# A change to a kernel

A Trainium2 kernel in raw Bass. Each change is traced through the code before it is run; then its result is given, and at the end why.

## The inputs

From the reference program:

~~~python
kernel_name = 'mk_prb_d2_jaxref_r8_e4f409'
~~~

The reference program's inputs, by name, type and shape:

~~~text
L0_attn_x: float32 [16, 512, 128]
L0_attn_Wq: float32 [128, 128]
L0_attn_Wk: float32 [128, 128]
L0_attn_Wv: float32 [128, 128]
L0_attn_Wo: float32 [128, 128]
L0_attn_W_down_kv: float32 [128, 32]
L0_attn_W_up_k: float32 [32, 128]
L0_attn_W_up_v: float32 [32, 128]
L0_ffn_g1: float32 [128]
L0_ffn_w_qkv: float32 [128, 384]
L0_ffn_w_o: float32 [128, 128]
L0_ffn_g2: float32 [128]
L0_ffn_w_router: float32 [128, 8]
L0_ffn_w1: float32 [8, 128, 256]
L0_ffn_w2: float32 [8, 256, 128]
L1_attn_w_qkv: float32 [128, 3072]
L1_attn_w_out: float32 [1024, 128]
L1_attn_ln_g: float32 [128]
L1_attn_ln_b: float32 [128]
L1_attn_mem_beta: float32 [1, 16, 1, 1]
L1_ffn_weight: float32 [128, 128]
L1_ffn_bias: float32 [128]
~~~

## The kernel

This version passes the check below. Parts that the changes do not touch are left out, as marked.

~~~python
from contextlib import ExitStack
import numpy as np
import concourse.bass as bass
from concourse import mybir
F32 = mybir.dt.float32
BF16 = mybir.dt.bfloat16
I32 = mybir.dt.int32
U32 = mybir.dt.uint32
ALU = mybir.AluOpType
ACT = mybir.ActivationFunctionType
AX = mybir.AxisListType
P = 128
# ... lines 13 to 27 left out
def clear(nc, sems):
    nums = sorted(s.num for s in sems)
# ... lines 30 to 34 left out
def fold_weights(nc, c, W):
    with ExitStack() as ctx:
        sb = lambda n, s, d=F32: ctx.enter_context(nc.sbuf_tensor(n, s, d))
        sem = lambda n: ctx.enter_context(nc.semaphore(n))
# ... lines 39 to 94 left out
def front(nc, c, W, nb, K=2):
    with ExitStack() as ctx:
# ... lines 97 to 113 left out
        x_in, stats, factors, normed, v_step, p_step = (sem(n) for n in "x_in stats factors normed v_step p_step".split())
        turned, turned_cp, pa, qa_cp, ka_cp, va_cp = (sem(n) for n in "turned turned_cp pa qa_cp ka_cp va_cp".split())
        pb, roped_ps, roped, vb_cp, squared, normsq, nmax = (sem(n) for n in "pb roped_ps roped vb_cp squared normsq nmax".split())
        part1, rest1, part2, part3, stored, ones_set = (sem(n) for n in "part1 rest1 part2 part3 stored ones_set".split())
# ... lines 118 to 122 left out
        with nc.Fori(0, nb // K) as i:
            clear(nc, sems)
            with nc.Block() as block:
                @block.sync
                def _(sp):
                    for k in range(K):
                        sp.dma_start(x[:, k], c["x"][bass.ds(i * K + k, 1)].rearrange("o (c p) d -> p (o c) d", p=P)).then_inc(x_in, 16)
                    n = 0
                    for k in range(K):
                        sp.wait_ge(normed, k + 1)
                        sp.dma_start(c["xn_d"][bass.ds(i * K + k, 1)].rearrange("o (c p) d -> p (o c) d", p=P), xn[:, k]).then_inc(stored, 16)
                        n += 1
                    for k in range(K):
                        for a in range(2):
                            sp.wait_ge((va_cp, vb_cp)[a], k + 1)
                            sp.dma_start(c["v_d"][bass.ds((i * K + k) * 2 + a, 1)].rearrange("o p f -> p (o f)"),
                                         v[:, k, a].rearrange("p c f -> p (c f)")).then_inc(stored, 16)
                            n += 1
                    for k in range(K):
                        for t in range(4):
                            sp.wait_ge(part3, 4 * k + t + 1)
                            dst = c["parts_d"][bass.ds((i * K + k) * 4 + t, 1)].rearrange("o s p f -> p (o s) f")
                            sp.dma_start(dst[:, 0:3], parts[:, k, t]).then_inc(stored, 16)
                            n += 1
                            if t % 2 == 0:
                                sp.dma_start(dst[:, 3:5], parts[:, k, t, 0:2]).then_inc(stored, 16)
                                n += 1
                    sp.wait_ge(stored, 16 * n)
                @block.gpsimd
                def _(pool):
# ... lines 153 to 168 left out
                    def split(k, t):
                        pool.wait_ge(part1, 4 * k + t + 1)
                        pool.tensor_tensor(res[:, k, t], qk[:, k, t], parts[:, k, t, 0], ALU.subtract).then_inc(rest1, 1)
                        pool.wait_ge(part2, 4 * k + t + 1)
                        pool.tensor_tensor(parts[:, k, t, 2], res[:, k, t], parts[:, k, t, 1], ALU.subtract).then_inc(part3, 1)
                    for k in range(K):
# ... lines 175 to 179 left out
                        split(k, 0)
                        split(k, 1)
# ... lines 182 to 184 left out
                        split(k, 2)
                        split(k, 3)
# ... lines 187 to 248 left out
                def _(dve):
# ... lines 250 to 282 left out
                    for k in range(K):
                        dve.wait_ge(normsq, k + 1)
                        for t in range(2):
                            ins = dve.tensor_reduce(W["nmax"][:, bass.ds(i * (2 * K) + 2 * k + t, 1)], ps[0:H, 4 * k + 2 + t, :], AX.X, ALU.max)
                        ins.then_inc(nmax, 1)
                    dve.wait_ge(nmax, K)
def attend(nc, c, W, nb):
    with ExitStack() as ctx:
# ... lines 291 to 309 left out
        on = sb("on", [P, KB, 2, NC, D])
# ... lines 311 to 314 left out
        v_in, filled, read_v, read_a, exped = (sem(n) for n in "v_in filled read_v read_a exped".split())
        pv, ot_cp, job, job_read, m_ready = (sem(n) for n in "pv ot_cp job job_read m_ready".split())
        m_in = [sem(f"m_in{n}") for n in range(4 * KB)]
        stored, v_step, p_step = (sem(n) for n in "stored v_step p_step".split())
# ... lines 319 to 338 left out
        for G, e in enumerate(groups):
# ... lines 340 to 345 left out
        for n, what in sorted(wishes, key=lambda w: w[0]):
# ... lines 347 to 363 left out
        with nc.Fori(0, nb // KB) as i:
            clear(nc, sems)
            with nc.Block() as block:
                @block.sync
                def _(sp):
                    def operand(dst, bb, t, rot, h0, nh, sem_):
                        src = c["parts_d"][bass.ds((i * KB + bb) * 4 + t, 1)][:, rot:rot + 3]
# ... lines 371 to 402 left out
                    for a in range(2 * KB):
                        sp.dma_start(v[:, a // 2, a % 2].rearrange("p c f -> p (c f)"),
                                     c["v_d"][bass.ds(i * (2 * KB) + a, 1)].rearrange("o p f -> p (o f)")).then_inc(v_in, 16)
# ... lines 406 to 410 left out
                    for _, load, n in sorted(steps, key=lambda w: w[0]):
                        load(n)
                    for bb in range(KB):
                        for a in range(2):
                            last = max(n for n, j in enumerate(jobs) if j[0] == "OT" and j[2][:2] == ("AT"[a], bb))
                            sp.wait_ge(job_read, last + 1)
                            sp.dma_start(c["on_d"][bass.ds((i * KB + bb) * 2 + a, 1)].rearrange("o p f -> p (o f)"),
                                         on[:, bb, a].rearrange("p c f -> p (c f)")).then_inc(stored, 16)
                    sp.wait_ge(stored, 16 * 2 * KB)
# ... lines 420 to 582 left out
def tail(nc, c, W, nb, K=2):
    with ExitStack() as ctx:
# ... lines 585 to 590 left out
        on, onT = sb("on", [P, K, 2, NC, D]), sb("onT", [P, K, 2, S])
# ... lines 592 to 596 left out
        on_t, on_cp, outp, h_sum, x1d, stats, factors, xfd, xft, xfc = (
            sem(n) for n in "on_t on_cp outp h_sum x1d stats factors xfd xft xfc".split())
        hdone, logit, lsub, lexp, probd, stored, v_step, p_step = (sem(n) for n in "hdone logit lsub lexp probd stored v_step p_step".split())
        flat = lambda ap: ap.rearrange("p c d -> p (c d)")
        with nc.Fori(0, nb // K) as i:
            clear(nc, sems)
            with nc.Block() as block:
                @block.sync
                def _(sp):
                    seq = lambda t, k: t[bass.ds(i * K + k, 1)].rearrange("o (c p) d -> p (o c) d", p=P)
                    for k in range(K):
                        for a in range(2):
                            sp.dma_start(flat(on[:, k, a]), c["on_d"][bass.ds((i * K + k) * 2 + a, 1)].rearrange("o p f -> p (o f)")).then_inc(loaded[k], 16)
                        sp.dma_start(x[:, k], seq(c["x"], k)).then_inc(loaded[k], 16)
                        sp.dma_start(xn[:, k], seq(c["xn_d"], k)).then_inc(loaded[k], 16)
                    for k in range(K):
                        sp.wait_ge(x1d, k + 1)
                        sp.dma_start(seq(c["x1_d"], k), x1[:, k]).then_inc(stored, 16)
                        sp.wait_ge(hdone, k + 1)
                        sp.dma_start(seq(c["h_d"], k), hs[:, k]).then_inc(stored, 16)
                    for k in range(K):
                        sp.wait_ge(xfd, k + 1)
                        sp.dma_start(seq(c["xf_d"], k), xf[:, k]).then_inc(stored, 16)
                    for k in range(K):
                        sp.wait_ge(probd, k + 1)
                        sp.dma_start(c["pr_d"][:, bass.ds(i * K + k, 1)].rearrange("p o c e -> p (o c) e"), pr[:, k]).then_inc(stored, 16)
                    sp.wait_ge(stored, 64 * K)
# ... lines 624 to 730 left out
def attend_any(nc, c, W, nb):
    with ExitStack() as ctx:
# ... lines 733 to 746 left out
        on, onT = sb("on", [P, NC, D]), sb("onT", [P, S])
        ps = ctx.enter_context(nc.psum_tensor("an_ps", [P, 8, 512], F32))
        x_in, turned, turned_cp, proj, k_cp, qv_cp, masked = (sem(n) for n in "x_in turned turned_cp proj k_cp qv_cp masked".split())
        scored, clipped, reduced, maxed, exped = (sem(n) for n in "scored clipped reduced maxed exped".split())
        transposed, evacuated, pv, ot_cp, ot_t = (sem(n) for n in "transposed evacuated pv ot_cp ot_t".split())
        zeroed, inverted, weighed, on_t, on_cp, projo, based, added, stored = (
            sem(n) for n in "zeroed inverted weighed on_t on_cp projo based added stored".split())
        S0, TP0, OT, OTT, M0, M1 = 0, 2, 4, 5, 6, 7
        LAST = UNITS + 14
        def wait(eng, s, n):
            if n > 0:
                eng.wait_ge(s, n)
        with nc.Fori(0, nb) as i:
            clear(nc, sems)
            with nc.Block() as block:
                @block.sync
                def _(sp):
                    seq = lambda t: t[bass.ds(i, 1)].rearrange("o (c p) d -> p (o c) d", p=P)
                    for dst, src in ((xn, "xn_d"), (x, "x"), (x1, "x1_d")):
                        sp.dma_start(dst[:], seq(c[src])).then_inc(x_in, 16)
                    sp.wait_ge(added, 1)
                    sp.dma_start(seq(c["h_d"]), hs[:]).then_inc(stored, 16)
                    sp.wait_ge(stored, 16)
# ... lines 770 to 888 left out
def route(nc, c, W, R):
    with ExitStack() as ctx:
        sb = lambda n, s, d=F32: ctx.enter_context(nc.sbuf_tensor("rt_" + n, s, d))
        sem = lambda n: ctx.enter_context(nc.semaphore(n))
# ... lines 893 to 900 left out
        ones, before = sb("ones", [P, P]), sb("before", [P, P])
# ... lines 902 to 910 left out
        pt = sb("pt", [P, 2, 2], BF16)
# ... lines 912 to 934 left out
        def _(dve):
# ... lines 936 to 988 left out
            with dve.Fori(0, NT // 2) as i:
                for b in range(2):
                    dve.wait_ge(placed, i * 2 + 1)
                    dve.tensor_copy(pt[:, b], ptid[:, bass.ds(i * 2 + b, 1)].rearrange("p a b -> p (a b)"))
                    dve.tensor_tensor(onehot[:, b].rearrange("p (e s) -> p e s", e=E), slots[:],
                                      pos[:, :, bass.ds(i * 2 + b, 1)].broadcast_to([P, E, CAP]), ALU.is_equal).then_inc(hot, 1)
# ... lines 995 to 1002 left out
        def _(pe):
# ... lines 1004 to 1011 left out
            with pe.Fori(0, NT // 2) as i:
                for b in range(2):
                    pe.wait_ge(hot, i * 2 + b + 1)
                    for m in range(3):
                        w = min(512, E * CAP - 512 * m)
                        ins = pe.matmul(ps[0:2, 3 + m, 0:w], pt[:, b], onehot[:, b, 512 * m:512 * m + w],
# ... lines 1018 to 1023 left out
def experts(nc, c, W, R):
    with ExitStack() as ctx:
        sb = lambda n, s, d=F32: ctx.enter_context(nc.sbuf_tensor("ex_" + n, s, d))
        sem = lambda n: ctx.enter_context(nc.semaphore(n))
# ... lines 1028 to 1043 left out
        def _(pool):
            for m in range(2 * E):
                pool.indirect_dma_start(xe[0:HALF, m, :], None, c["xf_d"].rearrange("b s d -> (b s) d"),
                                        bass.IndirectOffsetOnAxis(rows[0:HALF, m, 0:1], 0)).then_inc(fetched[m // 2], 16)
                pool.indirect_dma_start(ge[0:HALF, m, :], None, c["gate_d"],
                                        bass.IndirectOffsetOnAxis(rows[0:HALF, m, 1:2], 0)).then_inc(fetched[m // 2], 16)
            for m in range(2 * E):
# ... lines 1051 to 1053 left out
                pool.indirect_dma_start(c["h_d"].rearrange("b s d -> (b s) d"),
                                        bass.IndirectOffsetOnAxis(rows[0:HALF, m, 0:1], 0), ye[0:HALF, m, :], None,
# ... lines 1056 to 1058 left out
        def _(pe):
            for e in range(E):
                b = e % 2
                pe.wait_ge(fetched[e], 64)
                if e >= 2:
                    pe.wait_ge(turned_cp, e - 1)
                for k in range(2):
                    ins = pe.transpose(ps[:, b, k * HALF:(k + 1) * HALF], xe[0:HALF, 2 * e + k, :], W["ident"][0:HALF, 0:HALF])
                ins.then_inc(turned, 1)
                pe.wait_ge(turned_cp, e + 1)
                pe.wait_ge(s_in, 32)
                if e >= 2:
                    pe.wait_ge(relued, e - 1)
                for f in range(2):
                    ins = pe.matmul(ps[:, 2 + b, f * CAP:(f + 1) * CAP], w1[:, e, f * P:(f + 1) * P], xeT[:, b], start=True, stop=True)
                ins.then_inc(hidden, 1)
                pe.wait_ge(relued, e + 1)
                if e >= 2:
                    pe.wait_ge(scaled, e - 1)
                for k in range(2):
                    for f in range(2):
                        ins = pe.matmul(ps[0:HALF, 4 + b, k * D:(k + 1) * D], hT[:, b, f, k * HALF:(k + 1) * HALF], w2[:, e, f, :],
                                        start=(f == 0), stop=(f == 1))
                ins.then_inc(out, 1)
        @block.scalar
        def _(act):
            for e in range(E):
                b = e % 2
                act.wait_ge(turned, e + 1)
                act.copy(xeT[:, b], ps[:, b, 0:CAP]).then_inc(turned_cp, 1)
                act.wait_ge(hidden, e + 1)
                act.activation(hT[:, b].rearrange("p f s -> p (f s)"), ps[:, 2 + b, 0:2 * CAP], ACT.Relu).then_inc(relued, 1)
        @block.vector
        def _(dve):
            for e in range(E):
                dve.wait_ge(out, e + 1)
                for k in range(2):
                    m = 2 * e + k
                    ins = dve.tensor_scalar(ye[0:HALF, m, :], ps[0:HALF, 4 + e % 2, k * D:(k + 1) * D], ge[0:HALF, m, e:e + 1], None, ALU.mult)
# ... lines 1098 to 1104 stand in the diff
QMAX = 448.0
Q_ROUND = 1.5 * 2.0 ** 20
Q_LEAST = 2.0 ** -6
def quantize(dve, link, dst, src, scale, tmp, mag):
    link(dve.tensor_scalar(tmp, src, scale, None, ALU.mult))
    link(dve.tensor_scalar(mag.bitcast(I32), tmp.bitcast(I32), 0x7F800000, None, ALU.bitwise_and))
    link(dve.tensor_scalar(mag, mag, Q_LEAST, Q_ROUND, ALU.max, ALU.mult))
    link(dve.tensor_tensor(tmp, tmp, mag, ALU.add))
    return dve.tensor_tensor(dst, tmp, mag, ALU.subtract)
def scale_factors(nc, c, V):
    with ExitStack() as ctx:
        sb = lambda n, s, d=F32: ctx.enter_context(nc.sbuf_tensor("sf_" + n, s, d))
        sem = lambda n: ctx.enter_context(nc.semaphore(n))
        NL = 4
        h = sb("h", [P, 2, NT // NL, D])
        st, mv = sb("st", [P, NT // NL, 6]), sb("mv", [P, NT // NL, 2])
        ve, rstd = sb("ve", [P, NT // NL]), sb("rstd", [P, NT // NL])
        half = sb("half", [P, NT // NL])
        lohi, am = sb("lohi", [P, 2, NT // NL]), sb("am", [P, NL, 2])
        top = sb("top", [P, 2])
        row, mrow, srow = sb("row", [2, P]), sb("mrow", [2, 1]), sb("srow", [2, 1])
        dia = sb("dia", [2, 2])
        ones2 = sb("ones2", [2, P])
        w, wT, tmp, mag = sb("w", [P, D]), sb("wT", [P, D]), sb("tmp", [P, D]), sb("mag", [P, D])
        beta = sb("beta", [P, H])
        ps = ctx.enter_context(nc.psum_tensor("sf_ps", [P, 8, 512], F32))
        s_w, s_h = sem("sf_w"), [sem("sf_h0"), sem("sf_h1")]
        step, stat, fact, used = sem("sf_step"), sem("sf_stat"), sem("sf_fact"), sem("sf_used")
        pe_s, act_s, halves = sem("sf_pe"), sem("sf_act"), sem("sf_halves")
        loads = [(V["wqkv"][:], c["w1qkv"]), (V["wout"][:], c["wout"].rearrange("(j p) d -> p j d", p=P)),
                 (V["g"][:], c["ln_g"]), (V["b"][:], c["ln_b"]), (V["bias"][:], c["bias"]), (beta[:], c["beta"]),
                 (V["ident"][:], c["ident"]), (V["cos"][:], c["cos1"]), (V["sin"][:], c["sin1"]), (V["mask"][:], c["mask1"]),
                 (w[:], c["wffn"])]
        block = ctx.enter_context(nc.Block())
        h_all = c["h_d"].rearrange("b (k p) d -> p (b k) d", p=P)
        K = NT // NL
        @block.sync
        def _(sp):
            for n in range(NL):
# ... lines 1144 to 1207 left out
            dve.wait_ge(act_s, 1)
            link(dve.tensor_scalar(V["beta"][:], V["beta"][:], 1.0, None, ALU.add))
            link(dve.reciprocal(V["beta"][:], V["beta"][:]))
            link(dve.tensor_scalar(V["rest"][:], V["beta"][:], -1.0, 1.0, ALU.mult, ALU.add))
            dve.wait_ge(pe_s, 2)
            link(dve.tensor_reduce(mrow[:], ps[0:2, 1, 0:P], AX.X, ALU.max))
            link(dve.tensor_scalar(mrow[:], mrow[:], 1e-12, None, ALU.max))
            link(dve.reciprocal(srow[:], mrow[:]))
            link(dve.tensor_scalar(srow[:], srow[:], QMAX, None, ALU.mult))
            dve.tensor_scalar(dia[:], V["ident"][0:2, 0:2], srow[:, 0:1], None, ALU.mult).then_inc(used, 1)
            dve.wait_ge(pe_s, 3)
            link(dve.tensor_copy(V["qs"][:, 0:2], ps[:, 2, 0:2]))
            link(dve.reciprocal(V["qs"][:, 2:4], V["qs"][:, 0:2]))
            link(dve.tensor_tensor(V["qs"][:, 4:5], V["qs"][:, 2:3], V["qs"][:, 3:4], ALU.mult))
            link(quantize(dve, link, V["wq"][:], wT[:], V["qs"][:, 1:2], tmp[:], mag[:]))
def scan(nc, c, V, out, nseg):
    with ExitStack() as ctx:
        sb = lambda n, s, d=F32: ctx.enter_context(nc.sbuf_tensor("sc_" + n, s, d))
        sems = []
        def sem(n):
            sems.append(ctx.enter_context(nc.semaphore("sc_" + n)))
            return sems[-1]
        ht, xn, xnn = sb("ht", [P, 2, BG, D]), sb("xn", [P, BG, D]), sb("xnn", [P, BG, D])
        y, hb = sb("y", [P, 2, BG, D]), sb("hb", [P, 2, BG, D])
        st, mv, sc = sb("st", [P, BG, 6]), sb("mv", [P, BG, 2]), sb("sc", [P, 4, BG])
        tq, mq, xq = sb("tq", [P, BG, D]), sb("mq", [P, BG, D]), sb("xq", [P, BG, D], BF16)
        xT, xqT = sb("xT", [P, 2, S]), sb("xqT", [P, 2, S], BF16)
        uu = V["uu"]
        sig = [sb("sq", [P, 4, S]), sb("sk", [P, 4, S])]
        skN = sb("skN", [P, 4, BG, P])
        ol = sb("ol", [P, 4, BG, 2, DH])
        ee, relu = sb("ee", [P, 2, S]), sb("relu", [P, 2, S])
        ra, rb = sb("ra", [P, 2, S]), sb("rb", [P, 2, S])
        rot = [sb("qr", [P, 2, S]), sb("kr", [P, 2, S])]
        GH = 2 * BG
        ss, pT = sb("ss", [P, 2, GH, SEG]), sb("pT", [P, 4, GH, SEG])
        mx, sm = sb("mx", [P, GH]), sb("sm", [P, 4, GH])
        rk, rq = sb("rk", [P, GH]), sb("rq", [P, GH])
        t1, t2 = sb("t1", [P, 2, GH, DH]), sb("t2", [P, 2, GH, DH])
# ... lines 1247 to 1253 stand in the diff
        def wait(eng, name, n):
            if n > 0:
                eng.wait_ge(G[name], n)
        flat = lambda ap: ap.rearrange("p g d -> p (g d)")
        by_pos = lambda ap: ap.rearrange("p (n i) -> p n i", i=SEG)
        table = lambda name, q: V[name][:, q].unsqueeze(1).broadcast_to([P, S // SEG, SEG])
        def linker(eng):
            count = [0]
            def link(ins):
                count[0] += 1
                ins.then_inc(G["step"], 1)
                eng.wait_ge(G["step"], count[0])
            return link
        def load(sp, seg, j):
            for f in range(B1):
                sp.dma_start(ht[32 * f:32 * f + 32, j % 2], h_seg[f, bass.ds(seg, 1)].rearrange("o i g d -> (o i) g d")).then_inc(G[f"h_in{j % 2}"], 16)
        def wait_h(eng, j):
            wait(eng, f"h_in{j % 2}", 64 * max(1, (j + 1) // 2))
        def moments(dve, link, j, n, k):
            src = (ht[:, j % 2], xn)[k]
            if k == 0:
                wait_h(dve, j)
            else:
                wait(dve, "xn_d", n)
            for g in range(BG):
                ins = dve.bn_stats(st[:, g], src[:, g])
            link(ins)
            for g in range(BG):
                ins = dve.bn_aggr(mv[:, g], st[:, g])
            link(ins)
            dve.tensor_scalar(sc[:, 2 * k], mv[:, :, 1], 1e-5, None, ALU.add).then_inc(G["stat"], 1)
        def root(pool, n, k):
            wait(pool, "stat", 2 * (n - 1) + k + 1)
            pool.tensor_tensor(sc[:, 2 * k + 1], sc[:, 2 * k], V["mhalf"][:, 0:BG], ALU.pow).then_inc(G["fact"], 1)
        def normalize(dve, j, n, k):
            dst, src = (xn, xnn)[k], (ht[:, j % 2], xn)[k]
            wait(dve, "fact", 2 * (n - 1) + k + 1)
            wait(dve, "xt", n - 1)
            for g in range(BG):
                ins = dve.tensor_scalar(dst[:, g], src[:, g], mv[:, g, 0:1], sc[:, 2 * k + 1, g:g + 1], ALU.subtract, ALU.mult)
            ins.then_inc(G[("xn_d", "xnn_d")[k]], 1)
        def add_bias(pool, j):
            wait_h(pool, j)
            pool.tensor_tensor(hb[:, j % 2], ht[:, j % 2], V["bias"][:].unsqueeze(1).broadcast_to([P, BG, D]), ALU.add).then_inc(G["hb_d"], 1)
# ... lines 1298 to 1316 left out
        def prepare(seg):
            with nc.Block() as block:
                @block.sync
                def _(sp):
                    load(sp, seg, 0)
                @block.vector
                def _(dve):
                    link = linker(dve)
                    for k in range(2):
                        moments(dve, link, 0, 1, k)
                        normalize(dve, 0, 1, k)
                    round_fp8(dve, link, 1)
                @block.gpsimd
                def _(pool):
                    for k in range(2):
                        root(pool, 1, k)
                    add_bias(pool, 0)
                @block.tensor
                def _(pe):
                    turn_x(pe, 0, 1)
                    turn_xq(pe, 1, 1)
                @block.scalar
                def _(act):
                    take_x(act, 0, 0, 1)
                    take_xq(act, 1, 0, 1)
        PT = PER * PAIRS
        STEPS = PT + 4
        inside = lambda p: 0 <= p < PT
        starts = range(0, PT, PAIRS)
        def turn(seg, more):
            readied = {j: PAIRS * (j - 1) for j in range(1, PER + (1 if more else 0))}
            at_step = lambda s, off: [j for j, first in readied.items() if s == first + off]
            users, freed = {}, []
            def user(key, name, count):
                users[key] = len(freed)
                freed.append((name, count))
            for s in range(STEPS):
                if s < PT:
                    user(("q", s), "rp", 2 * s + 1)
                    user(("v", s), "v_c", s + 1)
                    user(("k", s), "rp", 2 * s + 2)
                for j in at_step(s, 5):
# ... lines 1359 to 1366 stand in the diff
                    wait(pe, *freed[users[key] - 2])
# ... lines 1368 to 1388 stand in the diff
                        p, which = divmod(n, 2)
                        wait(pool, "mn", n + 1)
                        wait(pool, "qr_s", p - 3)
                        wait(pool, "skt", p - 3)
                        pool.tensor_tensor(sig[which][:, p % 4], ee[:, n % 2], relu[:, n % 2], ALU.add).then_inc(G["sg"], 1)
                        wait(pool, "rp", n + 1)
                        pool.tensor_tensor(by_pos(rb[:, n % 2]), by_pos(rb[:, n % 2]), table("sin", which), ALU.mult).then_inc(G["sn"], 1)
                        wait(pool, "sn", n + 1)
                        wait(pool, "sS", p - 1)
                        pool.tensor_tensor(rot[which][:, p % 2], ra[:, n % 2], rb[:, n % 2], ALU.add).then_inc(G["add_d"], 1)
                    for s in range(STEPS):
                        p = s - 2
                        if s < PT:
                            features(2 * s)
                        if inside(p):
                            new = uu[:, p % PAIRS, :, :, 0:DH]
                            wait(pool, "kd", p + 1)
                            wait(pool, "pvd", p + 1)
                            pool.tensor_tensor(new, new, t1[:, p % 2].rearrange("p (g h) d -> p g h d", h=2), ALU.subtract).then_inc(G["ud"], 1)
                        if s < PT:
                            features(2 * s + 1)
                        if inside(p):
                            wait(pool, "qd", p + 1)
                            wait(pool, "old", p + 1)
                            o = ol[:, p % 4].rearrange("p g h d -> p (g h d)")
                            pool.tensor_tensor(o, o, t2[:, p % 2].rearrange("p c d -> p (c d)"), ALU.add).then_inc(G["od"], 1)
                        for j in at_step(s, 1):
                            root(pool, j, 0)
                        for j in at_step(s, 3):
                            root(pool, j, 1)
                            wait(pool, "ffn_c", j - 1)
                            add_bias(pool, j)
                @block.tensor
                def _(pe):
                    def project(n):
                        p, which = divmod(n, 2)
                        free_bank(pe, "qk"[which], p)
                        col = 1024 * which + p % PAIRS * P
                        pe.matmul(ps[:, bank_of("qk"[which], p), :], V["wqkv"][:, col:col + P], xT[:, p // PAIRS % 2], start=True, stop=True).then_inc(G["pj"], 1)
                    def values(p):
                        free_bank(pe, "v", p)
                        col = 2048 + p % PAIRS * P
                        for g in range(BG):
                            ins = pe.matmul(ps[:, bank_of("v", p), g * P:(g + 1) * P], xT[:, p // PAIRS % 2, g * P:(g + 1) * P], V["wqkv"][:, col:col + P],
                                            start=True, stop=True)
                        ins.then_inc(G["vp"], 1)
                    def recall(p, which, done):
                        for g in range(BG):
                            for f in range(B1):
                                at_ = g * P + 32 * f
                                ins = pe.matmul(ps[32 * f:32 * f + 32, 2 + g // 2, (g % 2) * 2 * VE:(g % 2 + 1) * 2 * VE],
                                                sig[which][:, p % 4, at_:at_ + 32], V["mem"][:, p % PAIRS, 4 * g + f, :], start=True, stop=True)
                        ins.then_inc(G[done], 1)
                    def update(p, fs):
                        for f in fs:
                            for g in range(BG):
                                for hh in range(2):
                                    ins = pe.matmul(ps[64 * hh:64 * hh + 64, 4 + f % 2, g * VE:(g + 1) * VE],
                                                    skN[32 * f:32 * f + 32, p % 4, g, 64 * hh:64 * hh + 64],
                                                    uu[32 * f:32 * f + 32, p % PAIRS, g, hh, :], start=True, stop=True)
                        ins.then_inc(G["up"], 1)
                    for s in range(STEPS):
                        if s < PT:
                            if s in starts:
                                wait(pe, "xt_c", s // PAIRS)
# ... lines 1454 to 1456 left out
                        if inside(p):
                            wait(pe, "sg", 2 * p + 2)
                            wait(pe, "v_c", p + 1)
                            wait(pe, "qd", p)
                            wait(pe, "mu", 2 * (p - PAIRS + 1))
                            recall(p, 1, "kr_s")
                            wait(pe, "pt", p + 1)
                            wait(pe, "skc", p + 1)
                            wait(pe, "otc", p - 1)
                            for g in range(BG):
                                for hh in range(2):
                                    for f in range(B1):
                                        ch = 2 * g + hh
                                        ins = pe.matmul(ps[32 * f:32 * f + 32, 6, ch * DH:(ch + 1) * DH], pT[32 * f:32 * f + 32, p % 4, ch, :],
                                                        uu[32 * f:32 * f + 32, p % PAIRS, g, hh, 0:DH], start=True, stop=True)
                            ins.then_inc(G["pvd"], 1)
                        p = s - 1
                        if inside(p):
                            wait(pe, "add_d", 2 * p + 2)
                            wait(pe, "mu", 2 * (s - 3))
# ... lines 1477 to 1487 left out
                        if inside(p):
                            wait(pe, "kd", p + 1)
                            recall(p, 0, "qr_s")
                        p = s - 1
                        if inside(p):
                            wait(pe, "sg", 2 * p + 2)
                            wait(pe, "old", p)
                            for g in range(BG):
                                ins = pe.transpose(ps[:, 6, g * P:(g + 1) * P], sig[1][:, p % 4, g * P:(g + 1) * P], V["ident"][:])
                            ins.then_inc(G["skt"], 1)
                        p = s - 3
                        if inside(p):
                            wait(pe, "ud", p + 1)
                            wait(pe, "skc", p + 1)
                            wait(pe, "smask", min(s, PT))
                            wait(pe, "mu", 2 * p)
                            update(p, (0, 1))
                            wait(pe, "od", p + 1)
                            wait(pe, "skc", min(s, PT))
                            wait(pe, "old", min(p + 2, PT))
                            wait(pe, "otc", p)
                            for g in range(BG):
                                ins = pe.transpose(ps[:, 6, g * P:(g + 1) * P], ol[:, p % 4, g].rearrange("p h d -> p (h d)"), V["ident"][:])
                            ins.then_inc(G["ott"], 1)
                        p = s - 4
                        if inside(p):
                            h = p % PAIRS
                            wait(pe, "otc", p + 1)
                            if h == 0:
                                wait(pe, "ydone", p // PAIRS)
                            for g in range(BG):
                                ins = pe.matmul(ps[:, 7, g * P:(g + 1) * P], oT[:, p % 2, g * P:(g + 1) * P], V["wout"][:, h],
                                                start=(h == 0 and g == 0), stop=(h == PAIRS - 1 and g == BG - 1))
                            ins.then_inc(G["oproj"], 1)
                        p = s - 3
                        if inside(p):
                            wait(pe, "mu", 2 * p + 1)
                            update(p, (2, 3))
                        for j in at_step(s, 5):
                            free_bank(pe, "x", j)
                            turn_x(pe, bank_of("x", j), j)
# ... lines 1529 to 1536 stand in the diff
                                ins = pe.matmul(ps[:, bank_of("ffn", j), g * P:(g + 1) * P], xqT[:, j % 2, g * P:(g + 1) * P], V["wq"][:], start=True, stop=True)
                            ins.then_inc(G["ffn"], 1)
                @block.scalar
                def _(act):
                    def features(n):
                        x = ps[:, bank_of("qk"[n % 2], n // 2), :]
                        wait(act, "pj", n + 1)
                        wait(act, "sg", n - 1)
                        act.activation(ee[:, n % 2], x, ACT.Relu, scale=-1.0)
                        act.activation(relu[:, n % 2], x, ACT.Relu).then_inc(G["ex"], 1)
                        wait(act, "ex", n + 1)
                        act.activation(ee[:, n % 2], ee[:, n % 2], ACT.Exp, scale=-1.0).then_inc(G["mn"], 1)
                    for s in range(STEPS):
                        if s < PT:
                            features(2 * s)
                            wait(act, "vp", s + 1)
                            wait(act, "up", 2 * (s - PAIRS + 1))
                            act.copy(uu[:, s % PAIRS, :, :, 0:DH], ps[:, bank_of("v", s), :].rearrange("p (g h d) -> p g h d", h=2, d=DH)).then_inc(G["v_c"], 1)
                            features(2 * s + 1)
                        p = s - 1
                        if inside(p):
                            wait(act, "sx", p + 1)
                            act.activation(ss[:, p % 2], ss[:, p % 2], ACT.Exp).then_inc(G["se"], 1)
                            wait(act, "skt", p + 1)
                            wait(act, "up", 2 * (p - 3))
                            act.copy(skN[:, p % 4].rearrange("p g r -> p (g r)"), ps[:, 6, :]).then_inc(G["skc"], 1)
                        p = s - 3
                        if inside(p):
                            wait(act, "ott", p + 1)
                            wait(act, "oproj", p - 1)
                            act.copy(oT[:, p % 2], ps[:, 6, :]).then_inc(G["otc"], 1)
                        for j in at_step(s, 5):
                            take_x(act, bank_of("x", j), j, j)
                        for j in at_step(s, 6):
                            take_xq(act, bank_of("xq", j), j, j)
                @block.vector
                def _(dve):
                    link = linker(dve)
                    def rope(n):
# ... lines 1576 to 1582 left out
                    def update(p, k):
                        wait(dve, "up", 2 * p + k + 1)
                        for hh in range(2):
                            rows = slice(64 * hh, 64 * hh + 64)
                            m = V["mem"][rows, p % PAIRS].rearrange("p (g f) v -> p f g v", f=B1)[:, 2 * k:2 * k + 2, :, hh * VE:(hh + 1) * VE]
                            ins = dve.tensor_tensor(m, m, ps[rows, 4:6, 0:BG * VE].rearrange("p b (g v) -> p b g v", g=BG), ALU.add)
                        ins.then_inc(G["mu"], 1)
                    def share(name, p):
                        h = p % PAIRS
                        return V[name][:, 2 * h:2 * h + 2].unsqueeze(1).broadcast_to([P, BG, 2])
                    for s in range(STEPS):
# ... lines 1594 to 1596 left out
                        if inside(p):
                            wait(dve, "kr_s", p + 1)
                            link(dve.reciprocal(rk[:].rearrange("p (b c) -> p b c", b=2), recalled[:, :, :, DH]))
                            wait(dve, "ud", p - 1)
                            dve.tensor_tensor(by_bank(t1[:, p % 2]), recalled[:, :, :, 0:DH],
                                              bc(rk[:].rearrange("p (b c) -> p b c", b=2), DH), ALU.mult).then_inc(G["kd"], 1)
                            wait(dve, "pvd", p + 1)
                            wait(dve, "pt", p + 1)
                            wait(dve, "ott", p - 3)
                            dve.tensor_tensor(ol[:, p % 4].rearrange("p g h d -> p (g h) d"), ps[:, 6, :].rearrange("p (c d) -> p c d", d=DH),
                                              bc(sm[:, p % 4], DH), ALU.mult).then_inc(G["old"], 1)
                        p = s - 1
                        if inside(p):
                            wait(dve, "sS", p + 1)
                            by_head = ss[:, p % 2].rearrange("p (g h) j -> p h g j", h=2)
                            dve.tensor_tensor(by_head, ps[:, 4:6, 0:P].rearrange("p b (g j) -> p b g j", j=SEG),
                                              V["mask"][:].unsqueeze(1).unsqueeze(1).broadcast_to([P, 2, BG, SEG]), ALU.add).then_inc(G["smask"], 1)
                            wait(dve, "smask", p + 1)
                            link(dve.tensor_reduce(mx[:], ss[:, p % 2], AX.X, ALU.max))
                            dve.tensor_tensor(ss[:, p % 2], ss[:, p % 2], bc(mx[:], SEG), ALU.subtract).then_inc(G["sx"], 1)
                        if s < PT:
                            rope(2 * s + 1)
                        p = s - 2
                        if inside(p):
                            wait(dve, "qr_s", p + 1)
                            r = rq[:].rearrange("p (b c) -> p b c", b=2)
                            link(dve.tensor_scalar(r, recalled[:, :, :, DH], 1e-6, None, ALU.add))
                            link(dve.reciprocal(rq[:], rq[:]))
                            pairs = rq[:].rearrange("p (g h) -> p g h", h=2)
                            link(dve.tensor_tensor(pairs, pairs, share("beta", p), ALU.mult))
                            wait(dve, "od", p - 1)
                            dve.tensor_tensor(by_bank(t2[:, p % 2]), recalled[:, :, :, 0:DH], bc(r, DH), ALU.mult).then_inc(G["qd"], 1)
                        p = s - 3
                        if inside(p):
                            update(p, 0)
                        p = s - 1
                        if inside(p):
                            wait(dve, "se", p + 1)
                            dve.transpose(pT[:, p % 4].rearrange("p c j -> p (c j)"), ss[:, p % 2].rearrange("p c j -> p (c j)"))
                            s_ = sm[:, p % 4]
                            link(dve.tensor_reduce(s_, ss[:, p % 2], AX.X, ALU.add))
                            link(dve.reciprocal(s_, s_))
                            pairs = s_.rearrange("p (g h) -> p g h", h=2)
                            dve.tensor_tensor(pairs, pairs, share("rest", p), ALU.mult).then_inc(G["pt"], 1)
                        p = s - 3
                        if inside(p):
                            update(p, 1)
                        for k in range(2):
                            for j in at_step(s, 2 * k + 1):
                                moments(dve, link, j, j, k)
                            for j in at_step(s, 2 * k + 2):
# ... lines 1648 to 1658 stand in the diff
                        if inside(p) and p % PAIRS == PAIRS - 1:
                            j = p // PAIRS
                            wait(dve, "oproj", p + 1)
                            wait(dve, "ffn_c", j + 1)
                            dve.tensor_tensor(flat(y[:, j % 2]), flat(y[:, j % 2]), ps[:, 7, :], ALU.add).then_inc(G["ydone"], 1)
        clear(nc, sems)
        prepare(0)
        if nseg > PER:
            with nc.Fori(0, nseg // PER - 1) as i:
                clear(nc, sems)
                turn(i * PER, True)
        clear(nc, sems)
        turn(nseg - PER, False)
def block1_tensors(nc, ctx):
    sb = lambda n, s, d=F32: ctx.enter_context(nc.sbuf_tensor("v_" + n, s, d))
    shapes = dict(wqkv=[P, 3072], wout=[P, PAIRS, D], g=[P, 1], b=[P, 1], bias=[P, D], beta=[P, H], rest=[P, H],
                  ident=[P, P], cos=[P, 2, SEG], sin=[P, 2, SEG], mask=[P, SEG], qs=[P, 5], mem=[P, PAIRS, NB, 2 * VE],
                  uu=[P, PAIRS, BG, 2, VE], mhalf=[P, BG])
    V = {n: sb(n, s) for n, s in shapes.items()}
    V["wq"], V["ident_bf"] = sb("wq", [P, D], BF16), sb("ident_bf", [P, P], BF16)
    return V
def weights(nc, ctx):
    sb = lambda n, s, d=F32: ctx.enter_context(nc.sbuf_tensor("w_" + n, s, d))
    shapes = dict(wqA=[P, D], mk=[P, D], mv=[P, D], woA=[P, D], woB=[P, D], wB=[P, 5 * D], ident=[P, P],
                  decay=[P, NC, S], cmask=[P, S], hsum=[P, H], g2b=[P, D], wr=[P, E], mhalf=[P, 64],
                  nmax=[H, 2 * NB])
    W = {n: sb(n, s) for n, s in shapes.items()}
    W["ident_bf"], W["cmaskT"], W["flag"] = sb("ident_bf", [P, P], BF16), sb("cmaskT", [P, P], BF16), sb("flag", [1, 1], I32)
    return W
def shape_constants():
    f32 = np.float32
    pos = np.arange(S, dtype=f32)
    d = np.exp(f32(-0.01 * 0.01) * np.abs(pos[:, None] - pos[None, :])).astype(f32)
    decay = d.reshape(NC, P, S).transpose(1, 0, 2).copy()
    cmask = np.zeros((P, S), f32)
    cmask[:, S - P:] = np.where(np.arange(P)[None, :] <= np.arange(P)[:, None], 0.0, MASKED)
    hsum = (np.arange(P)[:, None] % H == np.arange(H)[None, :]).astype(f32)
    cmaskT = np.where(np.arange(P)[:, None] <= np.arange(P)[None, :], 0.0, MASKED).astype(f32)
    theta = (f32(10000.0) ** (f32(-2.0) * (np.arange(HD // 2, dtype=f32) / HD))).astype(f32)
    ang = (pos[:, None] * theta[None, :]).astype(f32)
# ... lines 1699 to 1766 left out
~~~

## The check

Each version is built for the chip and then run in the instruction-level simulator with its race detector on. The run must end, and the outputs must be finite and agree with the reference within bounds. A version can fail by a data race, a semaphore race, a deadlock, NaN or inf, wrong values, a read of memory that it has not written, or a refusal by the build. The simulator fills memory that was never written with NaN and refuses most reads of bytes that still belong to an earlier tile.

## Change 1, to the kernel above

~~~diff
--- before.py
+++ after.py
@@ -1098,7 +1098,7 @@
                 ins.then_inc(scaled, 1)
 B1, SEG, DH = 4, 32, 64
 NSEG = S // SEG
-PER = 2
+PER = 4
 BG = NB // B1
 PAIRS = H // 2
 VE = DH + 1
@@ -1247,7 +1247,7 @@
         oT = sb("oT", [P, 2, S])
         ps = ctx.enter_context(nc.psum_tensor("sc_ps", [P, 8, 512], F32))
         names = ("h_in0 h_in1 stat fact xn_d xnn_d xq_d step xt xt_c xqt xqt_c hb_d ffn ffn_c vp v_c pj ex mn rp sn sg add_d sS skt skc "
-                 "smask sx se pt pvd old kr_s qr_s kd ud qd od up mu ott otc oproj ydone stored").split()
+                 "smask sx se pt pvd old kr_s qr_s kd ud qd od up mu ott otc oproj ydone stored0 stored1").split()
         G = {n: sem(n) for n in names}
         h_seg = c["h_d"].rearrange("(g f) (s i) d -> f s i g d", f=B1, i=SEG)
         o_seg = out.rearrange("(g f) (s i) d -> f s i g d", f=B1, i=SEG)
@@ -1359,8 +1359,8 @@
                     user(("x", j), "xt_c", j)
                 for j in at_step(s, 6):
                     user(("xq", j), "xqt_c", j)
-                if s - 1 in starts:
-                    user(("ffn", (s - 1) // PAIRS), "ffn_c", (s - 1) // PAIRS + 1)
+                if s - 7 in starts:
+                    user(("ffn", (s - 7) // PAIRS), "ffn_c", (s - 7) // PAIRS + 1)
             bank_of = lambda *key: users[key] % 2
             def free_bank(pe, *key):
                 if users[key] >= 2:
@@ -1368,21 +1368,18 @@
             with nc.Block() as block:
                 @block.sync
                 def _(sp):
-                    for j in sorted(readied):
-                        if j > 2:
-                            wait(sp, "xn_d", j - 2)
-                            wait(sp, "hb_d", j - 2)
-                        if j <= 2:
-                            load(sp, seg + j, j)
+                    for j in sorted(readied)[:2]:
+                        load(sp, seg + j, j)
                     for j in range(PER):
                         wait(sp, "ydone", j + 1)
                         for f in range(B1):
-                            sp.dma_start(o_seg[f, bass.ds(seg + j, 1)].rearrange("o i g d -> (o i) g d"), y[32 * f:32 * f + 32, j % 2]).then_inc(G["stored"], 16)
+                            sp.dma_start(o_seg[f, bass.ds(seg + j, 1)].rearrange("o i g d -> (o i) g d"), y[32 * f:32 * f + 32, j % 2]).then_inc(G[f"stored{j % 2}"], 16)
                         if j + 3 in readied:
                             wait(sp, "xn_d", j + 1)
                             wait(sp, "hb_d", j + 1)
                             load(sp, seg + j + 3, j + 3)
-                    sp.wait_ge(G["stored"], 64 * PER)
+                    for k in range(2):
+                        wait(sp, f"stored{k}", 64 * (PER // 2))
                 @block.gpsimd
                 def _(pool):
                     def features(n):
@@ -1529,8 +1526,8 @@
                         for j in at_step(s, 6):
                             free_bank(pe, "xq", j)
                             turn_xq(pe, bank_of("xq", j), j)
-                        if s - 1 in starts:
-                            j = (s - 1) // PAIRS
+                        if s - 7 in starts:
+                            j = (s - 7) // PAIRS
                             free_bank(pe, "ffn", j)
                             wait(pe, "xqt_c", j)
                             for g in range(BG):
@@ -1648,11 +1645,11 @@
                                 normalize(dve, j, j, k)
                         for j in at_step(s, 5):
                             round_fp8(dve, link, j)
-                        if s - 1 in starts:
-                            j = (s - 1) // PAIRS
+                        if s - 7 in starts:
+                            j = (s - 7) // PAIRS
                             wait(dve, "ffn", j + 1)
                             wait(dve, "hb_d", j)
-                            wait(dve, "stored", 64 * (j - 1))
+                            wait(dve, f"stored{j % 2}", 64 * (j // 2))
                             dve.scalar_tensor_tensor(flat(y[:, j % 2]), ps[:, bank_of("ffn", j), :], V["qs"][:, 4:5], flat(hb[:, j % 2]),
                                                      ALU.mult, ALU.add).then_inc(G["ffn_c"], 1)
                         p = s - 4
~~~

### Trace

1. The hunks in order.
 - `PER` goes 2 to 4. This sets `PT`, `STEPS`, `starts`, `readied`, the SP loops and the `Fori` trip count.
 - `names` loses `stored` and gains `stored0 stored1`.
 - In the `users` table the ffn entry moves from `s - 1` to `s - 7`. This touches PSUM banks 0 and 1.
 - On SP, `load` covers `sorted(readied)[:2]`, the stores increment `stored{j % 2}`, and the end waits are split.
 - PE issues the ffn matmuls at `s - 7`, reading `xqT[:, j % 2]`.
 - DVE runs the ffn epilogue at `s - 7`, writing `y[:, j % 2]` from `hb[:, j % 2]`, with a wait on `stored{j % 2}`.

2. Constants. `wqkv=[P, 3072]` with `col = 1024 * which + p % PAIRS * P` gives PAIRS = 8. The 512-wide bank filled by BG pieces of P gives BG = 4, NB = 16 and S = 512, so NSEG = 16. Then PT = 32, STEPS = 36 and starts = 0, 8, 16, 24. `readied` is {1:0, 2:8, 3:16, 4:24} with `more`, and {1:0, 2:8, 3:16} without. The `Fori` makes 16/4 − 1 = 3 trips and the last turn begins at 12. PER is even, so j = 4 of one turn has the same slot parity as j = 0 of the next.

3. Are the input loads complete? SP loads j = 1 into `ht[1]` and j = 2 into `ht[0]` at once. At store trip j = 0 it finds 3 in `readied`, waits for `xn_d` 1 and `hb_d` 1, and loads 3 into `ht[1]`. Trip 1 waits for 2 and 2 and loads 4 into `ht[0]`, only with `more`. Trips 2 and 3 ask for 5 and 6, which are absent. Every j is loaded exactly once.
 - The old first loop's waits sat on j > 2 only, where no load followed. Their removal loses no guard, since the later `load` carries its own.
 - `xn_d` 1 comes after `moments` and `normalize` have read `ht[1]`, and `hb_d` 1 after `add_bias` has.

4. Do the load counts fit? `wait_h` asks 64 for j = 1 and j = 2, and 128 for j = 3 and j = 4. Could load 3's increments meet the wait for load 1? Load 3 is issued after `xn_d` 1 and `hb_d` 1, whose producers both passed `h_in1` 64. The DMA page of the Trainium skill warns that two in-flight DMAs sharing a semaphore can satisfy a wait early. Here the generations are separated, and within one generation all four transfers are awaited as 64.

5. Can load 3 arrive too late and close a cycle? It follows `ydone` 1, which DVE gives at s − 4 = 7, so s = 11. `moments` for j = 3 runs at s = 17. Load 4 follows `ydone` 2 at s = 19 and is needed at s = 25. Both lie forward in order.

6. Does `y` reuse hold? The ffn epilogue runs at s = 7, 15, 23, 31 for j = 0..3, and the final add at s = 11, 19, 27, 35, inside STEPS = 36. At j = 2 DVE waits for `stored0` 64. Store 0's four DMAs give exactly 64, issued after `ydone` 1. Store 2 cannot be issued until `ydone` 3, which comes after that wait, so it cannot fill the count. At j = 3 `stored1` 64 works the same way with store 1. j = 0 and 1 ask for zero and `wait` skips them. The end waits ask 64 * (4 // 2) = 128 on each, which is two stores of 64. The split is exact, and `clear` follows with nothing in flight.

7. Does `hb` survive the six-step delay? `add_bias(j)` runs at 8(j−1)+3 behind `wait(pool, "ffn_c", j - 1)`. For j = 2 (s = 11) it needs `ffn_c` 1, given at DVE step 7. For j = 3 (s = 19) it needs 2, from step 15. For j = 4 (s = 27) it needs 3, from step 23. The guarded reader is ffn j − 2, the last user of that slot. The reader's own `wait(dve, "hb_d", j)` is met at 8(j−1)+3. No cycle, and no overwrite.

8. Does `xqT` survive? ffn j reads `xqT[j % 2]` at PE steps 7, 15, 23, 31. `take_xq` overwrites for j = 2 at step 14, j = 3 at 22, j = 4 at 30. Its lines are left out, so any wait on `ffn` in it is unseen. `prepare` calls it with n = 1 and runs no ffn, so a wait of form `ffn ≥ n` would already hang there. A wait of n − 1 at n = 2 needs ffn 1, from step 7. On the data side, the copy at step 14 needs the transpose `turn_xq` of step 14, which PE issues after ffn 0, and the tensor page says matmuls complete in program order. The read side has `xqt_c` ≥ j: ffn 1 needs 1, produced at step 6.

9. Do the bank table and PE order still agree? At step 7 the users are q7, v7, k7, ffn0; at step 6 they are q6, v6, k6, xq1. PE's printed order puts x, xq and then ffn at the end of a step, as the table does. The order inside lines 1454–1456 is left out but is untouched.
 - ffn0 waits for v7's `v_c` 8, from ACT step 7.
 - v7 waits for xq1's `xqt_c` 1, from the end of ACT step 6.
 - q8 waits for k7's `rp` 16.
 - v8 waits for ffn0's `ffn_c` 1, the end of DVE step 7.
 Does DVE step 7 need PE step 8? Its printed waits are `kr_s`, `pvd`, `sS`, `qr_s` and `up` of step 7, then `ffn` 1; PE issues all of them before step 8. No cycle. Bank parity comes from the same list on PE and DVE, and `ffn_c` is incremented by the very read that frees the bank.

10. Do the longer rings hold for p = 16..31? `uu` reuse waits for `up` 2(s − 7); at s = 16 this is 18, the two update halves for p = 0..8. `recall` waits for `mu` 2(p − 7). Bank 7 at p = 16 waits for `ydone` 2, from step 19, and PE reaches it at s = 20. `xt_c` at s = 24 asks 3, given at step 21. `take_x(2)` at step 13 overwrites `xT[0]`, last read by PE at step 7 and ordered by that step's earlier transposes. All these formulas run in p rather than in PER.

11. Build matters. No buffer grows; one semaphore is added and goes through `sem`, so `clear` covers it. All printed uses of `stored` in this function are renamed. `link` counts roughly double, but both the count and the semaphore restart each turn. The Trainium skill does not say what the largest semaphore value is. Operand shapes are unchanged.

12. Weighing. No fault was found. The riskiest access is the DVE write of `y[:, j % 2]` at j = 2 over a slot that a DMA reads, closed by `wait(dve, f"stored{j % 2}", 64 * (j // 2))` on a semaphore of that slot alone. The remaining risk lies in left-out helper lines and in the longer program. The forecast is that the version passes.

Verdict before the run: it passes the check (chance of passing: 90 in 100).

### Result

The version passed the check.

## Why change 1 passed

A near version failed with a semaphore race:

~~~text
SemaphoreRace: DVE (I-23654) waits for semaphore $153 sc_stored >= 128, which can be met by SP (I-15094) (incremented it to 80), SP (I-15095) (incremented it to 96), SP (I-15096) (incremented it to 112), SP (I-15097) (incremented it to 128) and also by SP (I-15099) (incremented it to 144), SP (I-15100) (incremented it to 160), SP (I-15101) (incremented it to 176), SP (I-15102) (incremented it to 192): on hardware the wait may pass after either.
~~~

From that version to this one:

~~~diff
--- before.py
+++ after.py
@@ -1248,5 +1248,5 @@
         ps = ctx.enter_context(nc.psum_tensor("sc_ps", [P, 8, 512], F32))
         names = ("h_in0 h_in1 stat fact xn_d xnn_d xq_d step xt xt_c xqt xqt_c hb_d ffn ffn_c vp v_c pj ex mn rp sn sg add_d sS skt skc "
-                 "smask sx se pt pvd old kr_s qr_s kd ud qd od up mu ott otc oproj ydone stored").split()
+                 "smask sx se pt pvd old kr_s qr_s kd ud qd od up mu ott otc oproj ydone stored0 stored1").split()
         G = {n: sem(n) for n in names}
         h_seg = c["h_d"].rearrange("(g f) (s i) d -> f s i g d", f=B1, i=SEG)
@@ -1369,19 +1369,16 @@
                 @block.sync
                 def _(sp):
-                    for j in sorted(readied):
-                        if j > 2:
-                            wait(sp, "xn_d", j - 2)
-                            wait(sp, "hb_d", j - 2)
-                        if j <= 2:
-                            load(sp, seg + j, j)
+                    for j in sorted(readied)[:2]:
+                        load(sp, seg + j, j)
                     for j in range(PER):
                         wait(sp, "ydone", j + 1)
                         for f in range(B1):
-                            sp.dma_start(o_seg[f, bass.ds(seg + j, 1)].rearrange("o i g d -> (o i) g d"), y[32 * f:32 * f + 32, j % 2]).then_inc(G["stored"], 16)
+                            sp.dma_start(o_seg[f, bass.ds(seg + j, 1)].rearrange("o i g d -> (o i) g d"), y[32 * f:32 * f + 32, j % 2]).then_inc(G[f"stored{j % 2}"], 16)
                         if j + 3 in readied:
                             wait(sp, "xn_d", j + 1)
                             wait(sp, "hb_d", j + 1)
                             load(sp, seg + j + 3, j + 3)
-                    sp.wait_ge(G["stored"], 64 * PER)
+                    for k in range(2):
+                        wait(sp, f"stored{k}", 64 * (PER // 2))
                 @block.gpsimd
                 def _(pool):
@@ -1653,5 +1650,5 @@
                             wait(dve, "ffn", j + 1)
                             wait(dve, "hb_d", j)
-                            wait(dve, "stored", 64 * (j - 1))
+                            wait(dve, f"stored{j % 2}", 64 * (j // 2))
                             dve.scalar_tensor_tensor(flat(y[:, j % 2]), ps[:, bank_of("ffn", j), :], V["qs"][:, 4:5], flat(hb[:, j % 2]),
                                                      ALU.mult, ALU.add).then_inc(G["ffn_c"], 1)
~~~

The easiest place to break was reuse of `y[:, j % 2]`. With `PER = 4`, DVE writes at j = 2 and j = 3 a slot that an earlier store reads.

The near version kept one count, `wait(dve, "stored", 64 * (j - 1))`, which asks 128 at j = 3. Store 2 goes out after `ydone` 3 (step 27), before DVE's j = 3 wait at step 31, and SP waits for no `stored` between stores. The message names both ways to 128: I-15094 to I-15097 (80 to 128) or I-15099 to I-15102 (144 to 192), the second and third groups of four increments by 16, which are stores 1 and 2. The wait could then pass while store 1 still reads `y[:, 1]`.

The rule is in the message and in the Trainium skill's DMA page: DMAs in flight that share a semaphore can meet each other's counts, so slots that are in flight together and waited for separately need one each.

Here `G[f"stored{j % 2}"]` and `wait(dve, f"stored{j % 2}", 64 * (j // 2))` ask 64 of `stored1` at j = 3. Only stores 1 and 3 increment it, and store 3 needs `ydone` 4, which DVE gives after that wait. j = 2 works alike on `stored0`.

At `PER = 2` the old wait asked −64 and 0, so it was skipped; each slot held one segment's output per turn.

The trace in hindsight. Step 6 decided it: store 2 "cannot fill the count" at j = 2, and j = 3 was closed alike on `stored1`. Step 12 named that wait as the riskiest place, at j = 2; the near run failed at the same wait, at j = 3.

Step 9 is incomplete: "Its printed waits are `kr_s`, `pvd`, `sS`, `qr_s` and `up`". Among PE's counts DVE step 7 also waits for `ott` 2 (p = 5, p − 3), which PE gives at step 4, so no cycle follows.

Step 8 rested on `take_xq` and `turn_xq`, which are left out. The pass settles these for the simulated schedule, along with step 11's doubt about the doubled link counts; the chip was not run.

To carry over. When a longer unroll makes a formerly skipped buffer-reuse wait active, check whether a later DMA on the same semaphore can be issued before that wait is passed and before the increments that it counts have arrived. If it can, the count does not name the slot's own store.
